# A change to a kernel

A Trainium2 kernel in raw Bass. Each change is traced through the code before it is run; then its result is given, and at the end why.

## The inputs

From the reference program:

~~~python
kernel_name = 'mk_gnn_preln_d4_gnn_r32_ae6f91'
~~~

The reference program's inputs, by name, type and shape:

~~~text
x: float32 [96, 1024]
src: int32 [1536]
dst: int32 [1536]
edge_type_5: int32 [1536]
edge_weight: float32 [1536]
L0_gnn_edge_type_weights: float32 [4]
L0_gnn_wq: float32 [1024, 1024]
L0_gnn_bq: float32 [1024]
L0_gnn_wk: float32 [1024, 1024]
L0_gnn_bk: float32 [1024]
L0_gnn_wv: float32 [1024, 1024]
L0_gnn_bv: float32 [1024]
L0_gnn_wiq: float32 [1024, 1024]
L0_gnn_biq: float32 [1024]
L0_gnn_wik: float32 [1024, 1024]
L0_gnn_bik: float32 [1024]
L0_gnn_wiv: float32 [1024, 1024]
L0_gnn_biv: float32 [1024]
L0_gnn_wo: float32 [1024, 1024]
L0_gnn_bo: float32 [1024]
L1_gnn_bias: float32 [1024]
L2_gnn_W: float32 [1024, 1024]
L2_gnn_b: float32 [1024]
L3_gnn_W1: float32 [1024, 256]
L3_gnn_b1: float32 [256]
L3_gnn_W2: float32 [256, 1024]
L3_gnn_b2: float32 [1024]
~~~

## The kernel

This version passes the check below.

~~~python
from contextlib import ExitStack
import concourse.bass as bass
from concourse import mybir
N = 96
D = 1024
H = 16
DH = D // H
MID = 256
E = 1536
P = 128
KT = D // P
EC = E // P
HALF = 512
ETYPES = 4
EPS = 1e-5
SCALE = DH ** -0.5
NEG = 1.0e30
TPC = 2
CW = TPC * D
STORED = ["q", "k", "v", "iq", "ik", "iv", "o", "W"]
STATIONARY = ["q", "k", "iq", "ik", "v", "iv"]
SPLIT = ["o", "W"]
CPL = KT // TPC
NCHUNK = len(STORED) * CPL + 2
def chunks_of(name):
    return [(name, i) for i in range(CPL)]
WHOLE = [c for name in STATIONARY for c in chunks_of(name)]
PARTED = [c for name in SPLIT for c in chunks_of(name)] + [("W1", 0), ("W2", 0)]
LOADS = WHOLE + PARTED
RAW_RING = 6
SPLIT_RING = 5
IN_FLIGHT = 3
WARM_UP = 10
KEEP_BUSY = (5, 4)
ROWS = N + 1
def gnn_kernel(nc, x, weights, bias_t, bias_rows, b1_row, edge_cols, edge_w, edge_rows, type_w, out):
    f32, f32r, bf16, i32 = (mybir.dt.float32, mybir.dt.float32r, mybir.dt.bfloat16, mybir.dt.int32)
    ALU = mybir.AluOpType
    ACT = mybir.ActivationFunctionType
    AX = mybir.AxisListType
    ctx = ExitStack()
    with ctx:
        def sb(name, shape, dt=f32):
            return ctx.enter_context(nc.sbuf_tensor(name, shape, dt))
        def sem(name):
            return ctx.enter_context(nc.semaphore(name))
        raw = sb("raw", [P, RAW_RING, CW])
        w_hi = sb("w_hi", [P, SPLIT_RING, CW], f32r)
        w_lo = sb("w_lo", [P, SPLIT_RING, CW], f32r)
        set_a, set_b = ((sb(f"{n}_hi", [P, KT, N], f32r), sb(f"{n}_lo", [P, KT, N], f32r))
                        for n in ("set_a", "set_b"))
        parts_of = {"attn": set_b, "ah2": set_a, "ah3": set_b, "ag": set_a}
        h_t = sb("h_t", [P, KT, N])
        q_t = sb("q_t", [P, KT, N])
        k_t = sb("k_t", [P, KT, N])
        xa = sb("xa", [ROWS, D])
        x_hi = sb("x_hi", [ROWS, D], f32r)
        x_lo = sb("x_lo", [ROWS, D], f32r)
        u = sb("u", [N, D])
        arena = sb("arena", [P, 4096])
        dst_oh = sb("dst_oh", [P, EC, 2, N], bf16)
        src_w = sb("src_w", [P, EC, 3, N], bf16)
        src_oh = arena[:, 0:EC * N // 2].bitcast(bf16).rearrange("p (c n) -> p c n", c=EC)
        probs = arena[0:N, 0:1536].rearrange("p (h m) -> p h m", h=H)
        q2t = arena[:, 1536:2304].rearrange("p (k n) -> p k n", k=KT)
        k2t = arena[:, 2304:3072].rearrange("p (k n) -> p k n", k=KT)
        probs_t = arena[0:N, 1536:3072].rearrange("p (h m) -> p h m", h=H)
        v2 = arena[0:N, 3072:4096]
        erow_i = arena[0:2, 1024:1024 + E].bitcast(i32)
        pick_x = sb("pick_x", [ROWS, N], f32r)
        pick_b = sb("pick_b", [DH + 1, 2, N], f32r)
        b_rows = xa[0:DH + 1, :]
        b_parts = sb("b_parts", [DH + 1, D], f32r)
        thirds = sb("thirds", [N, DH + 1])
        sum_r = sb("sum_r", [DH + 1, N], f32r)
        bt = sb("bt", [P, 6, KT])
        b1 = sb("b1", [1, MID])
        ecol_i = sb("ecol_i", [P, 3, EC], i32)
        ecol = sb("ecol", [P, 3, EC])
        ew = sb("ew", [P, EC])
        ew_parts = sb("ew_parts", [P, 3, EC], bf16)
        ew_rest = sb("ew_rest", [P, 2, EC])
        erow = arena[0:2, 3328:3328 + E // 2].bitcast(bf16)
        coef = sb("coef", [2, P], bf16)
        cell = sb("cell", [P, EC])
        later = sb("later", [P, P], bf16)
        junk = arena[:, 2560:2560 + E // 2].bitcast(bf16)
        n_later = sb("n_later", [P, EC])
        digit = sb("digit", [P, EC])
        tw = sb("tw", [P, ETYPES])
        spa = sb("spa", [P, ETYPES])
        spb = sb("spb", [P, ETYPES])
        sp = sb("sp", [P, ETYPES])
        code = sb("code", [P, EC])
        vtmp = sb("vtmp", [P, EC])
        vtmp2 = sb("vtmp2", [P, EC])
        iota_i = arena[:, 640:640 + N].bitcast(i32)
        iota = sb("iota", [P, N])
        ident = sb("ident", [P, P])
        ones = sb("ones", [P, N])
        eps_t = sb("eps_t", [P, 1])
        table = sb("table", [P, 1])
        stats = sb("stats", [N, 4, 4, 6])
        mv = sb("mv", [N, 4, 2])
        std = sb("std", [N, 4])
        rstd = sb("rstd", [N, 4])
        cnt = sb("cnt", [N, 2, N])
        deg = sb("deg", [N, 2])
        dsq = sb("dsq", [N, 2])
        dinv = sb("dinv", [N, 2])
        half_a = sb("half_a", [N, 2, N])
        a2t = sb("a2t", [N, N])
        a3t = sb("a3t", [N, N])
        a_s = sb("a_s", [N, N])
        w96t = sb("w96t", [N, N])
        mask = sb("mask", [N, N])
        cls = sb("cls", [N, N])
        cls_i = sb("cls_i", [N, N], i32)
        mtmp = sb("mtmp", [N, N])
        nmx = sb("nmx", [N, H])
        sm = sb("sm", [N, H])
        rs = sb("rs", [N, H])
        minus_mean = sm[:, 0:4]
        u1t = sb("u1t", [N, N])
        hid = u[:, 0:MID]
        ps = ctx.enter_context(nc.psum_tensor("ps", [P, 8, HALF], f32))
        def place(h):
            return 4 * (2 * (h // 8) + h % 2) + h % 8 // 2
        def v2_ps(b):
            return ps[0:N, 4 + b, MID:HALF]
        def v2_heads(b):
            return v2[:, b * MID:(b + 1) * MID]
        def yt_ps(i, b):
            return ps[:, 2 * i + b, 0:4 * N].rearrange("p (k n) -> p k n", k=4)
        PARTS = [(0, MID, MID + HALF), (1, MID + HALF, D), (2, 0, MID)]
        SL = [slice(a, b) for _, a, b in PARTS]
        def part_of(kt):
            return next(i for i, (_, a, b) in enumerate(PARTS) if a <= kt * P < b)
        def part_ps(i):
            bank, a, b = PARTS[i]
            return ps[0:N, bank, 0:b - a]
        raw_in = [sem(f"raw_in{i}") for i in range(RAW_RING)]
        hi_done = sem("hi_done")
        lo_done = sem("lo_done")
        whole_used = sem("whole_used")
        parted_used = sem("parted_used")
        consts = sem("consts")
        S = {}
        def ev(name):
            if name not in S:
                S[name] = sem(name)
            return S[name]
        y_slot = {"q": 0, "k": 1, "iq": 0, "ik": 1, "v": 0, "iv": 1}
        block = ctx.enter_context(nc.Block())
        def raw_slot(c):
            return LOADS.index(c) % RAW_RING
        def wait_raw(eng, c):
            eng.wait_ge(raw_in[raw_slot(c)], 16 * (LOADS.index(c) // RAW_RING + 1))
        def split_index(c):
            return PARTED.index(c)
        def released(c):
            name, i = c
            if i == CPL - 1:
                return ev({"o": "o_part"}[name]), {"o": 3}[name]
            return parted_used, sum(1 for n, j in PARTED[:split_index(c) + 1] if j < CPL - 1)
        def stored(c):
            name, i = c
            return NCHUNK - 2 + ["W1", "W2"].index(name) if name in ("W1", "W2") else STORED.index(name) * CPL + i
        def columns(tile):
            return slice(0, CW) if tile is None else slice(tile * D, (tile + 1) * D)
        bias_of = {"q": 0, "k": 1, "v": 2, "iq": 3, "ik": 4, "iv": 5}
        NCONST = 5 + EC
        @block.sync
        def _(sp_):
            sp_.dma_start(xa[0:N, :], x).then_inc(ev("x_in"), 16)
            for n, c in enumerate(LOADS):
                if n >= RAW_RING:
                    old = LOADS[n - RAW_RING]
                    if old in WHOLE:
                        sp_.wait_ge(whole_used, WHOLE.index(old) + 1)
                    else:
                        sp_.wait_ge(lo_done, TPC * (split_index(old) + 1))
                if IN_FLIGHT <= n < len(WHOLE):
                    wait_raw(sp_, LOADS[n - IN_FLIGHT])
                sp_.dma_start(raw[:, raw_slot(c), :], weights[stored(c)]).then_inc(raw_in[raw_slot(c)], 16)
                if c == ("iq", 1):
                    sp_.wait_ge(ev("x_parts"), 1)
                    for r in (0, 32):
                        sp_.dma_start(b_rows[r:r + 4, :], bias_rows).then_inc(ev("b_in"), 16)
                    sp_.dma_start(b_rows[DH:DH + 1, :], bias_rows[2:3, :]).then_inc(ev("b_in"), 16)
            sp_.wait_ge(ev("result"), 2)
            sp_.dma_start(out[:, MID:D], xa[0:N, MID:D]).then_inc(ev("stored0"), 16)
            sp_.wait_ge(ev("stored0"), 16)
        @block.gpsimd
        def _(pool):
            pool.iota(iota_i, pattern=[[1, N]], base=0, channel_multiplier=0).then_inc(consts, 1)
            pool.memset(ident[:], 0.0).then_inc(consts, 1)
            pool.memset(later[:], 1.0).then_inc(consts, 1)
            pool.wait_ge(consts, 3)
            pool.affine_select(out=ident[:], in_=ident[:], compare_op=ALU.not_equal, fill=1.0, base=0,
                               pattern=[[-1, P]], channel_multiplier=1).then_inc(consts, 1)
            pool.affine_select(out=later[:], in_=later[:], compare_op=ALU.is_gt, fill=0.0, base=0,
                               pattern=[[1, P]], channel_multiplier=-1).then_inc(consts, 1)
            for c in range(EC):
                pool.memset(digit[:, c:c + 1], 16.0 ** c).then_inc(consts, 1)
            pool.wait_ge(ev("ecol_f"), 1)
            step = ev("code_step")
            steps = [0]
            def chained(ins):
                steps[0] += 1
                ins.then_inc(step, 1)
                pool.wait_ge(step, steps[0])
            for t in range(ETYPES + 1):
                k = (t - 1) % ETYPES
                dst = code if t == 0 else vtmp
                chained(pool.tensor_scalar(dst[:], ecol[:, 2, :], float(t), 2.0 ** k, ALU.is_equal, ALU.mult))
                if t:
                    chained(pool.tensor_tensor(code[:], code[:], vtmp[:], ALU.add))
            pool.wait_ge(consts, NCONST)
            chained(pool.tensor_tensor(code[:], code[:], digit[:], ALU.mult))
            pool.wait_ge(ev("ew_in"), 16)
            chained(pool.tensor_copy(ew_parts[:, 0, :], ew[:]))
            chained(pool.tensor_tensor(ew_rest[:, 0, :], ew[:], ew_parts[:, 0, :], ALU.subtract))
            chained(pool.tensor_copy(ew_parts[:, 1, :], ew_rest[:, 0, :]))
            chained(pool.tensor_tensor(ew_rest[:, 1, :], ew_rest[:, 0, :], ew_parts[:, 1, :], ALU.subtract))
            chained(pool.tensor_copy(ew_parts[:, 2, :], ew_rest[:, 1, :]))
            pool.wait_ge(ev("onehots"), 2)
            for i in range(3):
                pool.tensor_tensor(src_w[:, :, i, :], src_oh,
                                   ew_parts[:, i, :].unsqueeze(2).broadcast_to((P, EC, N)),
                                   ALU.mult).then_inc(ev("edge_rows"), 1)
            pool.wait_ge(ev("last"), 1)
            chained(pool.tensor_tensor(code[:], code[:], n_later[:], ALU.mult))
            pool.tensor_tensor(dst_oh[:, :, 1, :], dst_oh[:, :, 0, :],
                               code[:].unsqueeze(2).broadcast_to((P, EC, N)), ALU.mult).then_inc(ev("edge_rows"), 1)
            pool.wait_ge(ev("present"), 1)
            pool.wait_ge(ev("classes"), 1)
            chained(pool.tensor_copy(cls[:], cls_i[:]))
            chained(pool.tensor_scalar(mask[:], mask[:], 1.0, NEG, ALU.subtract, ALU.mult))
            pool.wait_ge(ev("softplus"), 1)
            for j in range(ETYPES):
                k = (j + 1) % ETYPES
                chained(pool.tensor_scalar(mtmp[:], cls[:], float(j), sp[0:N, k:k + 1], ALU.is_equal, ALU.mult))
                last = pool.tensor_tensor(mask[:], mask[:], mtmp[:], ALU.add)
                if j < ETYPES - 1:
                    chained(last)
            last.then_inc(ev("mask"), 1)
            for b in range(4):
                pool.wait_ge(ev("row_sum"), b + 1)
                pool.tensor_tensor(probs[:, 4 * b:4 * b + 4, :], probs[:, 4 * b:4 * b + 4, :],
                                   rs[:, 4 * b:4 * b + 4].unsqueeze(2).broadcast_to((N, 4, N)),
                                   ALU.mult).then_inc(ev("normalized"), 1)
        @block.scalar
        def _(act):
            act.wait_ge(ev("eps"), 1)
            act.activation(table[:], eps_t[:], ACT.Sqrt).then_inc(ev("tables"), 1)
            act.dma_start(ecol_i[:], edge_cols).then_inc(ev("ecol_in"), 16)
            act.dma_start(erow_i, edge_rows).then_inc(ev("row_in"), 16)
            act.dma_start(tw[:], type_w).then_inc(ev("tw_in"), 16)
            act.dma_start(ew[:], edge_w).then_inc(ev("ew_in"), 16)
            act.dma_start(xa[N:ROWS, :], bias_rows[0:1, :]).then_inc(ev("rows_in"), 16)
            act.dma_start(bt[:], bias_t).then_inc(ev("bt_in"), 16)
            act.dma_start(b1[:], b1_row).then_inc(ev("b1_in"), 16)
            def split(c, tile=None):
                i = split_index(c)
                wait_raw(act, c)
                if i >= SPLIT_RING:
                    used, count = released(PARTED[i - SPLIT_RING])
                    act.wait_ge(used, count)
                s = columns(tile)
                act.activation(w_hi[:, i % SPLIT_RING, s], raw[:, raw_slot(c), s], ACT.Copy)\
                   .then_inc(hi_done, TPC if tile is None else 1)
            def leading_ps(name, tiles, per):
                for b in range(tiles // per):
                    act.wait_ge(ev(f"{name}_mm"), b + 1)
                    act.activation(parts_of[name][0][:, per * b:per * (b + 1), :],
                                   ps[:, 4 + b, 0:per * N].rearrange("p (k n) -> p k n", k=per),
                                   ACT.Copy).then_inc(ev(f"{name}_h"), 1)
            def root(i):
                act.wait_ge(ev(f"mv{i}"), 1)
                act.activation(std[:, i:i + 1], mv[:, i, 1:2], ACT.Sqrt, bias=eps_t[0:N, :]).then_inc(ev(f"std{i}"), 1)
            def centred_part(i, key):
                act.activation(minus_mean[:, i:i + 1], mv[:, i, 0:1], ACT.Copy, scale=-1.0).then_inc(ev(f"minus{i}"), 1)
                act.wait_ge(ev(f"minus{i}"), 1)
                act.activation(u[:, SL[0]], part_ps(0), ACT.Relu, bias=minus_mean[:, i:i + 1]).then_inc(ev(f"u0_{key}"), 1)
            root(0)
            act.wait_ge(ev("row_in"), 16)
            act.activation(erow, erow_i, ACT.Copy).then_inc(ev("erow"), 1)
            act.wait_ge(ev("tr_h"), 2)
            act.wait_ge(ev("h_t"), 1)
            act.activation(h_t[:, 4:8, :], ps[:, 3, 0:4 * N].rearrange("p (k n) -> p k n", k=4),
                           ACT.Copy).then_inc(ev("h_t"), 1)
            act.wait_ge(ev("neg_abs"), 1)
            act.activation(spb[:], spa[:], ACT.Exp).then_inc(ev("sp_exp"), 1)
            act.wait_ge(ev("sp_exp"), 1)
            act.activation(sp[:], spb[:], ACT.Ln, bias=1.0).then_inc(ev("sp_ln"), 1)
            act.wait_ge(ev("x_in"), 16)
            act.wait_ge(ev("rows_in"), 16)
            act.activation(x_hi[:], xa[:], ACT.Copy).then_inc(ev("x_hi"), 1)
            act.wait_ge(ev("deg"), 2)
            act.activation(dsq[:], deg[:], ACT.Sqrt).then_inc(ev("dsq"), 1)
            act.wait_ge(ev("dsq"), 1)
            act.activation(table[:], eps_t[:], ACT.Exp).then_inc(ev("tables"), 1)
            act.wait_ge(ev("b_in"), 48)
            act.activation(b_parts[:], b_rows, ACT.Copy).then_inc(ev("b_hi"), 1)
            for b in range(4):
                act.wait_ge(ev("row_max"), b + 1)
                for k in range(4):
                    h = 4 * b + k
                    last = act.activation(probs[:, h, :], probs[:, h, :], ACT.Exp, bias=nmx[:, h:h + 1], scale=-1.0,
                                          accum_out=sm[:, h:h + 1])
                last.then_inc(ev("exps"), 1)
            split(("o", 0))
            split(("o", 1))
            for b in range(4):
                act.wait_ge(ev("probs_tr"), b + 1)
                if b == 3:
                    act.wait_ge(ev("a2_sum"), 1)
                act.activation(probs_t[:, 4 * b:4 * b + 4, :],
                               ps[0:N, 4 + b, 0:4 * N].rearrange("p (h m) -> p h m", h=4),
                               ACT.Copy).then_inc(ev("probs_t"), 1)
            split(("o", 2))
            for b in (0, 2):
                act.wait_ge(ev("v2_tr"), b + 1)
                act.activation(v2_heads(b), v2_ps(b), ACT.Copy).then_inc(ev(f"v2_{b}"), 1)
            leading_ps("attn", KT, 2)
            split(("o", 3))
            split(("W", 0))
            split(("W", 1))
            act.wait_ge(ev("tables"), 2)
            act.activation(table[:], eps_t[:], ACT.Sqrt).then_inc(ev("tables"), 1)
            split(("W", 2))
            root(1)
            act.wait_ge(ev("w96_mm"), 1)
            act.activation(w96t[:], ps[0:N, 5, 0:N], ACT.Copy).then_inc(ev("w96t"), 1)
            act.wait_ge(ev("tr_u1"), 1)
            act.activation(u1t[:], ps[0:N, 4, 0:N], ACT.Copy).then_inc(ev("u1t"), 1)
            root(2)
            centred_part(2, "ah2")
            leading_ps("ah2", KT, 2)
            split(("W", 3))
            split(("W1", 0))
            split(("W2", 0))
            root(3)
            centred_part(3, "ah3")
            leading_ps("ah3", KT, 2)
            act.wait_ge(ev("hid_mm"), 1)
            for k in range(2):
                s = slice(k * P, (k + 1) * P)
                act.activation(hid[:, s], ps[0:N, 3, s], ACT.Relu).then_inc(ev("hid"), 1)
            leading_ps("ag", 2, 1)
            act.wait_ge(ev("result"), 3)
            act.dma_start(out[:, 0:MID], xa[0:N, 0:MID]).then_inc(ev("stored1"), 16)
            act.wait_ge(ev("stored1"), 16)
        @block.vector
        def _(dve):
            done = sem("dve_chain")
            chain = [0]
            def link(ins):
                chain[0] += 1
                ins.then_inc(done, 1)
                dve.wait_ge(done, chain[0])
            def split(c, tile=None):
                i = split_index(c)
                dve.wait_ge(hi_done, TPC * i + (TPC if tile is None else tile + 1))
                s = columns(tile)
                dve.tensor_tensor(w_lo[:, i % SPLIT_RING, s], raw[:, raw_slot(c), s],
                                  w_hi[:, i % SPLIT_RING, s].bitcast(f32), ALU.subtract)\
                   .then_inc(lo_done, TPC if tile is None else 1)
            def add_bias(name, dst, blocks=(0, 1)):
                for b in blocks:
                    if b == 0:
                        dve.wait_ge(ev(f"{name}_low"), 1)
                    else:
                        dve.wait_ge(whole_used, CPL * (STATIONARY.index(name) + 1))
                    dve.tensor_tensor(dst[:, 4 * b:4 * b + 4, :], yt_ps(y_slot[name], b),
                                      bt[:, bias_of[name], 4 * b:4 * b + 4].unsqueeze(2).broadcast_to((P, 4, N)),
                                      ALU.add).then_inc(ev(f"{name}_t"), 1)
            def rest_ps(name, tiles, per):
                for b in range(tiles // per):
                    s = slice(per * b, per * (b + 1))
                    hi, lo = parts_of[name]
                    dve.wait_ge(ev(f"{name}_h"), b + 1)
                    dve.tensor_tensor(lo[:, s, :], ps[:, 4 + b, 0:per * N].rearrange("p (k n) -> p k n", k=per),
                                      hi[:, s, :].bitcast(f32), ALU.subtract).then_inc(ev(f"{name}_l"), 1)
            def bn(i, seg, xt):
                return dve.bn_stats(stats[:, i, seg, :], xt)
            def aggregate(i, nseg):
                dve.bn_aggr(mv[:, i, :], stats[:, i, 0:nseg, :]).then_inc(ev(f"mv{i}"), 1)
            def reciprocal_std(i):
                dve.wait_ge(ev(f"std{i}"), 1)
                link(dve.reciprocal(rstd[:, i:i + 1], std[:, i:i + 1]))
            dve.memset(eps_t[:], EPS).then_inc(ev("eps"), 1)
            dve.memset(ones[:], 1.0).then_inc(ev("ones"), 1)
            link(dve.memset(thirds[:], 0.0))
            link(dve.memset(thirds[:, 2:DH:32], 1.0))
            dve.memset(thirds[:, DH:DH + 1], 1.0).then_inc(ev("thirds"), 1)
            link(dve.memset(coef[:], 1.0))
            dve.memset(coef[0:1, :], float(N)).then_inc(ev("coef"), 1)
            dve.wait_ge(ev("x_in"), 16)
            link(bn(0, 0, xa[0:N, 0:HALF]))
            link(bn(0, 1, xa[0:N, HALF:D]))
            aggregate(0, 2)
            dve.wait_ge(consts, 1)
            link(dve.tensor_copy(iota[:], iota_i))
            dve.wait_ge(ev("mv0"), 1)
            for hf in range(2):
                s = slice(hf * HALF, (hf + 1) * HALF)
                if hf:
                    reciprocal_std(0)
                    dve.wait_ge(consts, 5)
                    dve.tensor_scalar(a_s[:], ident[0:N, 0:N], rstd[:, 0:1], None, ALU.mult).then_inc(ev("scale0"), 1)
                dve.tensor_scalar(u[:, s], xa[0:N, s], mv[:, 0, 0:1], 0.0, ALU.subtract, ALU.max).then_inc(ev("h0"), 1)
            def one_hots(oh, k):
                dve.tensor_tensor(oh, iota[:].unsqueeze(1).broadcast_to((P, EC, N)),
                                  ecol[:, k, :].unsqueeze(2).broadcast_to((P, EC, N)),
                                  ALU.is_equal).then_inc(ev("onehots"), 1)
            dve.wait_ge(ev("tr_h"), 1)
            dve.tensor_copy(h_t[:, 0:4, :], ps[:, 2, 0:4 * N].rearrange("p (k n) -> p k n", k=4)).then_inc(ev("h_t"), 1)
            dve.wait_ge(ev("ecol_in"), 16)
            dve.tensor_copy(ecol[:], ecol_i[:]).then_inc(ev("ecol_f"), 1)
            dve.wait_ge(ev("ecol_f"), 1)
            dve.wait_ge(ev("erow"), 1)
            one_hots(src_oh, 0)
            one_hots(dst_oh[:, :, 0, :], 1)
            dve.wait_ge(ev("tw_in"), 16)
            link(dve.tensor_scalar(spa[:], tw[:], -1.0, None, ALU.mult))
            dve.tensor_tensor(spa[:], spa[:], tw[:], ALU.min).then_inc(ev("neg_abs"), 1)
            link(dve.tensor_scalar(vtmp2[:], ecol[:, 0, :], float(N), None, ALU.mult))
            link(dve.tensor_tensor(cell[:], vtmp2[:], ecol[:, 1, :], ALU.add))
            dve.wait_ge(ev("cells"), 1)
            dve.wait_ge(consts, NCONST)
            cells_ps = ps[:, 5:8, :].rearrange("p b n -> p (b n)")
            for c in range(EC):
                s = slice(P * c, P * c + P)
                dve.scalar_tensor_tensor(out=junk[:, s], in0=cells_ps[:, s], scalar=cell[:, c:c + 1], in1=later[:],
                                         op0=ALU.is_equal, op1=ALU.mult, accum_out=n_later[:, c:c + 1])\
                   .then_inc(ev("counted"), 1)
            dve.wait_ge(ev("counted"), EC)
            dve.tensor_scalar(n_later[:], n_later[:], 0.0, None, ALU.is_equal).then_inc(ev("last"), 1)
            dve.wait_ge(ev("sp_ln"), 1)
            link(dve.tensor_scalar(spa[:], tw[:], 0.0, None, ALU.max))
            dve.tensor_tensor(sp[:], sp[:], spa[:], ALU.add).then_inc(ev("softplus"), 1)
            dve.wait_ge(ev("bt_in"), 16)
            add_bias("q", q_t)
            dve.wait_ge(ev("x_hi"), 1)
            dve.tensor_tensor(x_lo[:], xa[:], x_hi[:].bitcast(f32), ALU.subtract).then_inc(ev("x_parts"), 1)
            dve.tensor_tensor(pick_x[:], ident[0:ROWS, 0:N], ident[0:ROWS, N:N + 1].broadcast_to((ROWS, N)),
                              ALU.add).then_inc(ev("x_parts"), 1)
            for i, r in ((0, 1), (1, 3)):
                dve.tensor_tensor(pick_b[:, i, :], ident[0:DH + 1, r:r + 1].broadcast_to((DH + 1, N)),
                                  ident[0:DH + 1, 32 + r:33 + r].broadcast_to((DH + 1, N)),
                                  ALU.add).then_inc(ev("x_parts"), 1)
            add_bias("k", k_t)
            dve.wait_ge(ev("graph_mm"), 1)
            dve.tensor_tensor(cnt[:, 0, :], ps[0:N, 5, 0:N], ident[0:N, 0:N], ALU.add).then_inc(ev("cnt0"), 1)
            link(dve.scalar_tensor_tensor(out=cls[:], in0=ident[0:N, 0:N], scalar=0.5, in1=ps[0:N, 5, N:2 * N],
                                          op0=ALU.mult, op1=ALU.max))
            dve.tensor_scalar(mask[:], cls[:], 0.0, None, ALU.is_gt).then_inc(ev("present"), 1)
            dve.tensor_scalar(cls_i[:], cls[:].bitcast(i32), 23, 3, ALU.logical_shift_right, ALU.bitwise_and)\
               .then_inc(ev("classes"), 1)
            dve.wait_ge(ev("cnt0"), 1)
            dve.tensor_reduce(deg[:, 0:1], cnt[:, 0, :], AX.X, ALU.add).then_inc(ev("deg"), 1)
            add_bias("iq", q2t)
            dve.wait_ge(ev("cnt_tr"), 1)
            link(dve.tensor_copy(cnt[:, 1, :], ps[0:N, 5, 2 * N:3 * N]))
            dve.tensor_reduce(deg[:, 1:2], cnt[:, 1, :], AX.X, ALU.add).then_inc(ev("deg"), 1)
            dve.wait_ge(ev("dsq"), 1)
            link(dve.reciprocal(dinv[:], dsq[:]))
            for i in range(2):
                dve.tensor_scalar(half_a[:, i, :], cnt[:, i, :], dinv[:, i:i + 1], None,
                                  ALU.mult).then_inc(ev("half_a"), 1)
            dve.wait_ge(ev("b_hi"), 1)
            dve.tensor_tensor(b_parts[32:36, :], b_rows[32:36, :], b_parts[32:36, :].bitcast(f32),
                              ALU.subtract).then_inc(ev("b_lo"), 1)
            add_bias("ik", k2t)
            dve.wait_ge(ev("half_tr"), 2)
            dve.tensor_scalar(a2t[:], ps[0:N, 3, 0:N], dinv[:, 0:1], None, ALU.mult).then_inc(ev("adjacency"), 1)
            dve.tensor_scalar(a3t[:], ps[0:N, 3, N:2 * N], dinv[:, 1:2], None, ALU.mult).then_inc(ev("adjacency"), 1)
            dve.wait_ge(ev("mask"), 1)
            def row_maximum(b):
                s = slice(4 * b, 4 * b + 4)
                dve.wait_ge(ev("scores"), b + 1)
                link(dve.scalar_tensor_tensor(out=probs[:, s, :],
                                              in0=ps[0:N, 4 + b, 0:4 * N].rearrange("p (h m) -> p h m", h=4),
                                              scalar=-SCALE, in1=mask[:].unsqueeze(1).broadcast_to((N, 4, N)),
                                              op0=ALU.mult, op1=ALU.subtract))
                dve.tensor_reduce(nmx[:, s], probs[:, s, :], AX.X, ALU.min).then_inc(ev("row_max"), 1)
            def reciprocal_sum(b):
                s = slice(4 * b, 4 * b + 4)
                dve.wait_ge(ev("exps"), b + 1)
                dve.reciprocal(rs[:, s], sm[:, s]).then_inc(ev("row_sum"), 1)
            for b in range(4):
                row_maximum(b)
            for b in range(4):
                reciprocal_sum(b)
            add_bias("v", k_t)
            dve.wait_ge(ev("probs_tr"), 4)
            link(dve.tensor_copy(sum_r[:], ps[0:DH + 1, 7, 4 * N:5 * N]))
            dve.tensor_tensor(sum_r[DH:DH + 1, :], ps[DH:DH + 1, 7, 4 * N:5 * N], sum_r[DH:DH + 1, :].bitcast(f32),
                              ALU.subtract).then_inc(ev("a2_sum"), 1)
            for i in range(2):
                split(("o", i))
            add_bias("iv", q_t)
            for b in (1, 3):
                dve.wait_ge(ev("v2_tr"), b + 1)
                dve.tensor_copy(v2_heads(b), v2_ps(b)).then_inc(ev(f"v2_{b}"), 1)
            rest_ps("attn", KT, 2)
            split(("o", 2))
            split(("o", 3))
            split(("W", 0))
            for i in range(3):
                dve.wait_ge(ev("o_part"), i + 1)
                bn(1, i, part_ps(i)).then_inc(ev("stats1"), 1)
            dve.wait_ge(ev("stats1"), 3)
            aggregate(1, 3)
            dve.wait_ge(ev("mv1"), 1)
            dve.tensor_scalar(u[:, 0:N], part_ps(2)[:, 0:N], mv[:, 1, 0:1], 0.0, ALU.subtract, ALU.max)\
               .then_inc(ev("u1"), 1)
            reciprocal_std(1)
            dve.tensor_scalar(a_s[:], ident[0:N, 0:N], rstd[:, 1:2], None, ALU.mult).then_inc(ev("as_l1"), 1)
            dve.wait_ge(ev("l1b_mm"), 1)
            bn(2, 0, part_ps(0))
            dve.wait_ge(ev("l1b_mm"), 2)
            bn(2, 1, part_ps(1))
            dve.wait_ge(ev("x2"), 1)
            link(bn(2, 2, part_ps(2)))
            def norm_and_scale(i, at, key):
                aggregate(i, 3)
                dve.wait_ge(ev(f"mv{i}"), 1)
                for part in (2, 1):
                    dve.tensor_scalar(u[:, SL[part]], part_ps(part), mv[:, i, 0:1], 0.0, ALU.subtract, ALU.max)\
                       .then_inc(ev(f"u{part}_{key}"), 1)
                    if part == 2:
                        reciprocal_std(i)
                        dve.tensor_scalar(a_s[:], at[:], rstd[:, i:i + 1], None, ALU.mult).then_inc(ev(f"as_{key}"), 1)
            norm_and_scale(2, a2t, "ah2")
            rest_ps("ah2", KT, 2)
            for i in (1, 2):
                split(("W", i))
            for t in range(TPC):
                split(("W", 3), t)
            split(("W1", 0))
            for i in range(3):
                dve.wait_ge(ev("W_part"), i + 1)
                link(bn(3, i, part_ps(i)))
            norm_and_scale(3, a3t, "ah3")
            rest_ps("ah3", KT, 2)
            split(("W2", 0))
            rest_ps("ag", 2, 1)
            for i in range(3):
                dve.wait_ge(ev("W2_part"), i + 1)
                dve.tensor_copy(xa[0:N, SL[i]], part_ps(i)).then_inc(ev("result"), 1)
        @block.tensor
        def _(pe):
            def mm(o, l, r, start, stop, shared=False):
                return pe.matmul(o, l, r, start=start, stop=stop, skip_group_check=shared)
            def wait_split(c, tile):
                pe.wait_ge(lo_done, TPC * split_index(c) + tile + 1)
            def operands(c, z):
                i = split_index(c)
                hi = w_hi[:, i % SPLIT_RING, :].rearrange("p (t n) -> p t n", t=TPC)
                lo = w_lo[:, i % SPLIT_RING, :].rearrange("p (t n) -> p t n", t=TPC)
                zh, zl = parts_of[z]
                return [(zh, hi), (zh, lo), (zl, hi)]
            def weights_stay(name, ci, z):
                c = (name, ci)
                wait_raw(pe, c)
                w = raw[:, raw_slot(c), :].rearrange("p (t n) -> p t n", t=TPC)
                def columns_of(ot, t):
                    kt = TPC * ci + t
                    for half in range(2):
                        r = slice(DH * half, DH * half + DH)
                        o = ot * P + DH * half
                        last = mm(ps[r, 2 * y_slot[name] + ot // 4, ot % 4 * N:ot % 4 * N + N], w[:, t, o:o + DH],
                                  z[:, kt, :], kt == 0 and ot % 4 == 0, kt == KT - 1, shared=True)
                    return last
                if ci < CPL - 1:
                    for t in range(TPC):
                        for ot in range(KT):
                            last = columns_of(ot, t)
                else:
                    for ot in range(KT):
                        for t in range(TPC):
                            last = columns_of(ot, t)
                        if ot == KT // 2 - 1:
                            last.then_inc(ev(f"{name}_low"), 1)
                last.then_inc(whole_used, 1)
            def chunk(c, z, outs):
                pairs = operands(c, z)
                for t in range(TPC):
                    wait_split(c, t)
                    kt = TPC * c[1] + t
                    for pi, (zp, w) in enumerate(pairs):
                        for acc, a, b in outs:
                            last = mm(acc, zp[:, kt, :], w[:, t, a:b], False, False, shared=True)
                last.then_inc(parted_used, 1)
            def last_chunks(chunks, z, outs, part_done):
                for oi, (acc, a, b) in enumerate(outs):
                    for c in chunks:
                        pairs = operands(c, z)
                        for t in range(TPC):
                            if oi == 0:
                                wait_split(c, t)
                            kt = TPC * c[1] + t
                            for pi, (zp, w) in enumerate(pairs):
                                stop = c == chunks[-1] and t == TPC - 1 and pi == len(pairs) - 1
                                last = mm(acc, zp[:, kt, :], w[:, t, a:b], False, stop, shared=True)
                        if oi == len(outs) - 1 and c != chunks[-1]:
                            last.then_inc(parted_used, 1)
                    last.then_inc(part_done, 1)
            def keep_busy(n):
                for _ in range(n):
                    mm(ps[:, 6, 0:P], ident[:], ident[:], True, True)
            def pair_of_halves(bank, k, rows, kt):
                for half in range(2):
                    r = slice(DH * half, DH * half + DH)
                    c0 = kt * P + DH * half
                    last = mm(ps[r, bank, k * N:(k + 1) * N], rows[:, c0:c0 + DH], a_s[:], True, True)
                return last
            pe.wait_ge(consts, 5)
            keep_busy(WARM_UP)
            pe.wait_ge(ev("scale0"), 1)
            for b in range(2):
                pe.wait_ge(ev("h0"), b + 1)
                for k in range(4):
                    kt = 4 * b + k
                    last = pair_of_halves(2 + b, k, u, kt)
                last.then_inc(ev("tr_h"), 1)
            pe.wait_ge(ev("h_t"), 1)
            weights_stay("q", 0, h_t)
            pe.wait_ge(ev("coef"), 1)
            pe.wait_ge(ev("erow"), 1)
            for b in range(3):
                last = mm(ps[:, 5 + b, :], coef[:], erow[:, b * HALF:(b + 1) * HALF], True, True)
            last.then_inc(ev("cells"), 1)
            weights_stay("q", 1, h_t)
            pe.wait_ge(ev("h_t"), 2)
            for ci in range(2, CPL):
                weights_stay("q", ci, h_t)
            for ci in range(CPL):
                weights_stay("k", ci, h_t)
            pe.wait_ge(ev("counted"), EC)
            pe.wait_ge(ev("edge_rows"), 4)
            for c in range(EC):
                last = mm(ps[0:N, 5, 0:2 * N], src_oh[:, c, :], dst_oh[:, c, :, :].rearrange("p a n -> p (a n)"),
                          c == 0, c == EC - 1)
            last.then_inc(ev("graph_mm"), 1)
            pe.wait_ge(ev("q_t"), 2)
            weights_stay("iq", 0, q_t)
            for ci in range(1, CPL):
                weights_stay("iq", ci, q_t)
            pe.wait_ge(ev("k_t"), 2)
            for ci in range(2):
                weights_stay("ik", ci, k_t)
            pe.wait_ge(ev("present"), 1)
            pe.transpose(ps[0:N, 5, 2 * N:3 * N], cnt[:, 0, :], ident[0:N, 0:N]).then_inc(ev("cnt_tr"), 1)
            for ci in range(2, CPL):
                weights_stay("ik", ci, k_t)
            pe.wait_ge(ev("iq_t"), 2)
            weights_stay("v", 0, h_t)
            pe.wait_ge(ev("half_a"), 2)
            pe.wait_ge(ev("ik_t"), 2)
            for i in range(2):
                pe.transpose(ps[0:N, 3, i * N:(i + 1) * N], half_a[:, i, :], ident[0:N, 0:N]).then_inc(ev("half_tr"), 1)
            for pair in range(2):
                for k in range(4):
                    for odd in range(2):
                        kt = 4 * pair + k
                        r = slice(DH * odd, DH * odd + DH)
                        last = mm(ps[0:N, 4 + 2 * pair + odd, k * N:(k + 1) * N], q2t[r, kt, :], k2t[r, kt, :], True, True)
                        if k == 3:
                            last.then_inc(ev("scores"), 1)
            for ci in range(1, CPL):
                weights_stay("v", ci, h_t)
            def transpose_probs(banks):
                for b in banks:
                    pe.wait_ge(ev("normalized"), b + 1)
                    for k in range(4):
                        last = pe.transpose(ps[0:N, 4 + b, k * N:(k + 1) * N], probs[:, 4 * b + k, :], ident[0:N, 0:N])
                    last.then_inc(ev("probs_tr"), 1)
            def attention(blocks):
                for b in blocks:
                    pe.wait_ge(ev(f"v2_{b}"), 1)
                    for k in range(4):
                        h = 4 * b + k
                        r = slice(DH * (h % 2), DH * (h % 2) + DH)
                        c0 = (k // 2) * N
                        last = mm(ps[r, 4 + b, c0:c0 + N], v2[:, h * DH:(h + 1) * DH], probs_t[:, place(h), :], True, True)
                    last.then_inc(ev("attn_mm"), 1)
            pe.wait_ge(ev("v_t"), 1)
            pe.wait_ge(ev("adjacency"), 2)
            for ci in range(2):
                weights_stay("iv", ci, k_t)
            transpose_probs(range(3))
            pe.wait_ge(ev("thirds"), 1)
            mm(ps[0:DH + 1, 7, 4 * N:5 * N], thirds[:], a2t[:], True, True)
            transpose_probs((3,))
            pe.wait_ge(ev("v_t"), 2)
            for ci in range(2, CPL):
                weights_stay("iv", ci, k_t)
            def transpose_v2(blocks):
                pe.wait_ge(ev("probs_t"), 4)
                for b in blocks:
                    pe.wait_ge(ev("iv_t"), b // 2 + 1)
                    for k in range(2):
                        last = pe.transpose(v2_ps(b)[:, k * P:(k + 1) * P], q_t[:, 2 * b + k, :], ident[:])
                    last.then_inc(ev("v2_tr"), 1)
            def into_parts(rows, of, parts, start=False):
                for i in parts:
                    _, c0, c1 = PARTS[i]
                    last = mm(part_ps(i), rows, of[:, c0:c1], start, False, shared=True)
                return last
            def residual_layer(name, z, blocks, part_done):
                outs = [(part_ps(i), a, b) for i, (_, a, b) in enumerate(PARTS)]
                for ci in range(CPL - 2):
                    pe.wait_ge(blocks, ci + 1)
                    chunk((name, ci), z, outs)
                pe.wait_ge(blocks, CPL)
                last_chunks([(name, 2), (name, 3)], z, outs, part_done)
            pe.wait_ge(ev("x_parts"), 4)
            into_parts(pick_x[:], x_hi, range(2), start=True)
            into_parts(pick_x[:], x_lo, range(2))
            pe.wait_ge(ev("iv_t"), 1)
            into_parts(pick_x[:], x_hi, (2,), start=True)
            into_parts(pick_x[:], x_lo, (2,))
            pe.wait_ge(ev("a2_sum"), 1)
            transpose_v2(range(4))
            attention(range(4))
            residual_layer("o", "attn", ev("attn_l"), ev("o_part"))
            def edge_weights(chunks):
                for c in chunks:
                    for i in range(3):
                        last = mm(ps[0:N, 5, 0:N], dst_oh[:, c, 0, :], src_w[:, c, i, :],
                                  c == 0 and i == 0, c == EC - 1 and i == 2)
                return last
            pe.wait_ge(ev("b_lo"), 1)
            pe.wait_ge(ev("stats1"), 1)
            into_parts(pick_b[:, 0, :], b_parts, (0,)).then_inc(ev("l1b_mm"), 1)
            edge_weights(range(EC)).then_inc(ev("w96_mm"), 1)
            pe.wait_ge(ev("as_l1"), 1)
            mm(ps[0:N, 4, 0:N], u[:, 0:N], a_s[:], True, True).then_inc(ev("tr_u1"), 1)
            into_parts(pick_b[:, 0, :], b_parts, (1,)).then_inc(ev("l1b_mm"), 1)
            into_parts(pick_b[:, 0, :], b_parts, (2,))
            pe.wait_ge(ev("u1t"), 1)
            pe.wait_ge(ev("w96t"), 1)
            mm(part_ps(2)[:, 0:N], u1t[:], w96t[:], False, False, shared=True).then_inc(ev("x2"), 1)
            keep_busy(KEEP_BUSY[0])
            def aggregation(key):
                pe.wait_ge(ev(f"as_{key}"), 1)
                for b in range(4):
                    for k in range(2):
                        kt = 2 * b + k
                        pe.wait_ge(ev(f"u{part_of(kt)}_{key}"), 1)
                        last = pair_of_halves(4 + b, k, u, kt)
                    last.then_inc(ev(f"{key}_mm"), 1)
            pe.wait_ge(ev("u2_ah2"), 1)
            into_parts(sum_r[:], b_parts, (2,))
            aggregation("ah2")
            into_parts(sum_r[:], b_parts, range(2))
            residual_layer("W", "ah2", ev("ah2_l"), ev("W_part"))
            pe.wait_ge(ev("b1_in"), 16)
            mm(ps[0:N, 3, 0:MID], ones[0:1, :], b1[:], True, False)
            keep_busy(KEEP_BUSY[1])
            aggregation("ah3")
            i = split_index(("W1", 0))
            hi_z, lo_z = parts_of["ah3"]
            for kt in range(KT):
                if kt % 4 == 0:
                    wait_split(("W1", 0), kt // 4)
                if kt % 2 == 0:
                    pe.wait_ge(ev("ah3_l"), kt // 2 + 1)
                s = slice(kt * MID, (kt + 1) * MID)
                hi, lo = w_hi[:, i % SPLIT_RING, s], w_lo[:, i % SPLIT_RING, s]
                mm(ps[0:N, 3, 0:MID], hi_z[:, kt, :], hi, False, False)
                mm(ps[0:N, 3, 0:MID], hi_z[:, kt, :], lo, False, False)
                last = mm(ps[0:N, 3, 0:MID], lo_z[:, kt, :], hi, False, kt == KT - 1)
            last.then_inc(ev("hid_mm"), 1)
            into_parts(pick_b[:, 1, :], b_parts, range(3))
            for k in range(2):
                pe.wait_ge(ev("hid"), k + 1)
                mm(ps[:, 4 + k, 0:N], hid[:, k * P:(k + 1) * P], a3t[:], True, True).then_inc(ev("ag_mm"), 1)
            for t in range(TPC):
                wait_split(("W2", 0), t)
            (zh, hi), (_, lo), (zl, _) = operands(("W2", 0), "ag")
            for n, (_, a, b) in enumerate(PARTS):
                for t in range(TPC):
                    pe.wait_ge(ev("ag_h"), t + 1)
                    for w in (hi, lo):
                        mm(part_ps(n), zh[:, t, :], w[:, t, a:b], False, False, shared=True)
                for t in range(TPC):
                    pe.wait_ge(ev("ag_l"), t + 1)
                    last = mm(part_ps(n), zl[:, t, :], hi[:, t, a:b], False, t == TPC - 1, shared=True)
                last.then_inc(ev("W2_part"), 1)
def kernel(**inputs):
    import numpy as np
    import concourse.bacc as bacc
    from concourse.bass_utils import run_bass_kernel_spmd
    a = {k: np.asarray(v) for k, v in inputs.items()}
    def chunks(w_kn):
        k, n = w_kn.shape
        return w_kn.reshape(k // (TPC * P), TPC, P, n).transpose(0, 2, 1, 3).reshape(-1, P, TPC * n)
    full = ["L0_gnn_wq", "L0_gnn_wk", "L0_gnn_wv", "L0_gnn_wiq", "L0_gnn_wik", "L0_gnn_wiv", "L0_gnn_wo", "L2_gnn_W"]
    w1 = a["L3_gnn_W1"].reshape(KT, P, MID).transpose(1, 0, 2).reshape(1, P, CW)
    weights = np.ascontiguousarray(np.concatenate([chunks(a[n].T) for n in full] + [w1, chunks(a["L3_gnn_W2"])]))
    cols = ["L0_gnn_bq", "L0_gnn_bk", "L0_gnn_bv", "L0_gnn_biq", "L0_gnn_bik", "L0_gnn_biv"]
    bias_t = np.ascontiguousarray(np.stack([a[n].reshape(KT, P).T for n in cols], axis=1))
    bias_rows = np.stack([a[n] for n in ("L0_gnn_bo", "L1_gnn_bias", "L2_gnn_b", "L3_gnn_b2")])
    edge_cols = np.ascontiguousarray(np.stack([a[n].reshape(EC, P).T for n in ("src", "dst", "edge_type_5")], axis=1))
    arrays = {
        "x": a["x"], "weights": weights, "bias_t": bias_t, "bias_rows": bias_rows,
        "b1_row": a["L3_gnn_b1"].reshape(1, MID), "edge_cols": edge_cols,
        "edge_w": np.ascontiguousarray(a["edge_weight"].reshape(EC, P).T),
        "edge_rows": np.ascontiguousarray(np.stack([a["src"], a["dst"]])),
        "type_w": np.ascontiguousarray(np.broadcast_to(a["L0_gnn_edge_type_weights"], (P, ETYPES))),
    }
    nc = bacc.Bacc("TRN2", target_bir_lowering=False, num_devices=1)
    aps = [nc.dram_tensor(n, v.shape, mybir.dt.from_np(v.dtype), kind="ExternalInput").ap() for n, v in arrays.items()]
    out = nc.dram_tensor("out", (N, D), mybir.dt.float32, kind="ExternalOutput").ap()
    gnn_kernel(nc, *aps, out)
    r = run_bass_kernel_spmd(nc, [arrays], core_ids=[0])
    return r.results[0]["out"]
~~~

## The check

Each version is built for the chip and then run in the instruction-level simulator with its race detector on. The run must end, and the outputs must be finite and agree with the reference within bounds. A version can fail by a data race, a semaphore race, a deadlock, NaN or inf, wrong values, a read of memory that it has not written, or a refusal by the build. The simulator fills memory that was never written with NaN and refuses most reads of bytes that still belong to an earlier tile.

## Change 1, to the kernel above

~~~diff
--- before.py
+++ after.py
@@ -30,7 +30,7 @@
 RAW_RING = 6
 SPLIT_RING = 5
 IN_FLIGHT = 3
-WARM_UP = 10
+WARM_UP = 15
 KEEP_BUSY = (5, 4)
 ROWS = N + 1
 def gnn_kernel(nc, x, weights, bias_t, bias_rows, b1_row, edge_cols, edge_w, edge_rows, type_w, out):
@@ -126,6 +126,8 @@
         ps = ctx.enter_context(nc.psum_tensor("ps", [P, 8, HALF], f32))
         def place(h):
             return 4 * (2 * (h // 8) + h % 2) + h % 8 // 2
+        def h_ps(b):
+            return ps[:, 2 + b, 0:2 * N].rearrange("p (k n) -> p k n", k=2)
         def v2_ps(b):
             return ps[0:N, 4 + b, MID:HALF]
         def v2_heads(b):
@@ -172,7 +174,9 @@
         NCONST = 5 + EC
         @block.sync
         def _(sp_):
-            sp_.dma_start(xa[0:N, :], x).then_inc(ev("x_in"), 16)
+            for hf in range(2):
+                s = slice(hf * HALF, (hf + 1) * HALF)
+                sp_.dma_start(xa[0:N, s], x[:, s]).then_inc(ev(f"x_in{hf}"), 16)
             for n, c in enumerate(LOADS):
                 if n >= RAW_RING:
                     old = LOADS[n - RAW_RING]
@@ -286,15 +290,15 @@
             root(0)
             act.wait_ge(ev("row_in"), 16)
             act.activation(erow, erow_i, ACT.Copy).then_inc(ev("erow"), 1)
-            act.wait_ge(ev("tr_h"), 2)
-            act.wait_ge(ev("h_t"), 1)
-            act.activation(h_t[:, 4:8, :], ps[:, 3, 0:4 * N].rearrange("p (k n) -> p k n", k=4),
-                           ACT.Copy).then_inc(ev("h_t"), 1)
+            for b in (2, 3):
+                act.wait_ge(ev("tr_h"), b + 1)
+                act.activation(h_t[:, 2 * b:2 * b + 2, :], h_ps(b), ACT.Copy).then_inc(ev("h_tb"), 1)
             act.wait_ge(ev("neg_abs"), 1)
             act.activation(spb[:], spa[:], ACT.Exp).then_inc(ev("sp_exp"), 1)
             act.wait_ge(ev("sp_exp"), 1)
             act.activation(sp[:], spb[:], ACT.Ln, bias=1.0).then_inc(ev("sp_ln"), 1)
-            act.wait_ge(ev("x_in"), 16)
+            for hf in range(2):
+                act.wait_ge(ev(f"x_in{hf}"), 16)
             act.wait_ge(ev("rows_in"), 16)
             act.activation(x_hi[:], xa[:], ACT.Copy).then_inc(ev("x_hi"), 1)
             act.wait_ge(ev("deg"), 2)
@@ -397,9 +401,9 @@
             dve.memset(thirds[:, DH:DH + 1], 1.0).then_inc(ev("thirds"), 1)
             link(dve.memset(coef[:], 1.0))
             dve.memset(coef[0:1, :], float(N)).then_inc(ev("coef"), 1)
-            dve.wait_ge(ev("x_in"), 16)
-            link(bn(0, 0, xa[0:N, 0:HALF]))
-            link(bn(0, 1, xa[0:N, HALF:D]))
+            for hf in range(2):
+                dve.wait_ge(ev(f"x_in{hf}"), 16)
+                link(bn(0, hf, xa[0:N, hf * HALF:(hf + 1) * HALF]))
             aggregate(0, 2)
             dve.wait_ge(consts, 1)
             link(dve.tensor_copy(iota[:], iota_i))
@@ -415,8 +419,9 @@
                 dve.tensor_tensor(oh, iota[:].unsqueeze(1).broadcast_to((P, EC, N)),
                                   ecol[:, k, :].unsqueeze(2).broadcast_to((P, EC, N)),
                                   ALU.is_equal).then_inc(ev("onehots"), 1)
-            dve.wait_ge(ev("tr_h"), 1)
-            dve.tensor_copy(h_t[:, 0:4, :], ps[:, 2, 0:4 * N].rearrange("p (k n) -> p k n", k=4)).then_inc(ev("h_t"), 1)
+            for b in range(2):
+                dve.wait_ge(ev("tr_h"), b + 1)
+                dve.tensor_copy(h_t[:, 2 * b:2 * b + 2, :], h_ps(b)).then_inc(ev("h_ta"), 1)
             dve.wait_ge(ev("ecol_in"), 16)
             dve.tensor_copy(ecol[:], ecol_i[:]).then_inc(ev("ecol_f"), 1)
             dve.wait_ge(ev("ecol_f"), 1)
@@ -618,24 +623,25 @@
                     c0 = kt * P + DH * half
                     last = mm(ps[r, bank, k * N:(k + 1) * N], rows[:, c0:c0 + DH], a_s[:], True, True)
                 return last
-            pe.wait_ge(consts, 5)
-            keep_busy(WARM_UP)
+            pe.wait_ge(ev("ones"), 1)
+            for _ in range(WARM_UP):
+                mm(ps[0:N, 6, 0:N], ones[:], ones[:], True, True)
             pe.wait_ge(ev("scale0"), 1)
-            for b in range(2):
-                pe.wait_ge(ev("h0"), b + 1)
-                for k in range(4):
-                    kt = 4 * b + k
-                    last = pair_of_halves(2 + b, k, u, kt)
+            for b in range(4):
+                pe.wait_ge(ev("h0"), b // 2 + 1)
+                for k in range(2):
+                    last = pair_of_halves(2 + b, k, u, 2 * b + k)
                 last.then_inc(ev("tr_h"), 1)
-            pe.wait_ge(ev("h_t"), 1)
+            pe.wait_ge(ev("h_ta"), 1)
             weights_stay("q", 0, h_t)
+            pe.wait_ge(ev("h_tb"), 2)
             pe.wait_ge(ev("coef"), 1)
             pe.wait_ge(ev("erow"), 1)
             for b in range(3):
                 last = mm(ps[:, 5 + b, :], coef[:], erow[:, b * HALF:(b + 1) * HALF], True, True)
             last.then_inc(ev("cells"), 1)
+            pe.wait_ge(ev("h_ta"), 2)
             weights_stay("q", 1, h_t)
-            pe.wait_ge(ev("h_t"), 2)
             for ci in range(2, CPL):
                 weights_stay("q", ci, h_t)
             for ci in range(CPL):
~~~

### Trace

1. The hunks in order.
- `WARM_UP` goes from 10 to 15.
- New `h_ps(b)`: bank 2+b, columns 0:192, as 2 blocks of 96.
- Sync: the load of `xa[0:N]` becomes two DMAs of 512 columns, on `x_in0` and `x_in1`.
- ACT: one copy of `h_t[:, 4:8]` from bank 3 becomes two copies from banks 4 and 5, on `h_tb`. The wait on `h_t` is gone, and `x_hi` waits on both x semaphores.
- DVE: each `bn` waits on its own half. The copy of `h_t[:, 0:4]` becomes two copies from banks 2 and 3, on `h_ta`.
- PE: the warm-up waits on `ones` rather than `consts` 5 and multiplies `ones` into `ps[0:96, 6, 0:96]`. The transposes fill four banks, and the waits around `weights_stay("q", ...)` move.

2. The x load. For hf=0, `xa[0:96, 0:512]` is written from `x[:, 0:512]` with `x_in0` += 16. For hf=1, columns 512:1024 go with `x_in1` += 16. Each DMA has its own semaphore, so 16 means that all of that half has landed. The Trainium skill's DMA page warns that two DMAs in flight on one semaphore can satisfy a wait early; here the names differ.

Which reads lie behind which wait? `bn(0, 0)` follows `x_in0` and `bn(0, 1)` follows `x_in1`. The `u` computations come later on DVE, after both waits. ACT's `x_hi` reads all 97 rows after `x_in0`, `x_in1` and `rows_in`. DVE's `x_lo` follows `x_hi`. The printed code has no remaining use of the old `x_in`.

The later overwrite of `xa` through `b_rows` waits for `x_parts` 1. That increment sits on `x_lo`, which itself follows `x_hi` and the linked `bn` reads. What of DVE's `u` reads of `xa`? Both carry `h0`, and PE waits for `h0` 2 before the transposes of b=2 and b=3. The q path leads from there to `q_t`, while DVE issues in order and `x_lo` follows a long run of waits, among them `tr_h`, which depends on `h0` 2 only from its third count. DVE now waits on `tr_h` 1 and 2 only, but for the second half there is also another chain: `add_bias("q")` waits for `q_low`, which PE raises after `h_tb` 2, after `tr_h` 4, after `h0` 2. `x_lo` comes after that, so the order holds.

3. The warm-up. `dve.memset(ones[:], 1.0).then_inc(ev("ones"), 1)` writes all [128, 96] in fp32. PE waits for 1. Stationary [128, 96] and moving [128, 96] give [96, 96], which matches `ps[0:N, 6, 0:N]`: 384 bytes in one bank, legal shapes and dtype. Trips 0 to 14 overwrite the same block with start and stop both true. Nobody reads bank 6 before `cells` fills it with start true, and PE writes complete in program order.

Removing `pe.wait_ge(consts, 5)` could expose `ident`. The next PE reads of `ident` are the transpose of `cnt` and the later ones. DVE does `wait_ge(consts, 5)` before the `a_s` instruction that increments `scale0`, and PE waits for `scale0` before any of them. `ident` is therefore ordered through DVE.

4. The transposes, for b=0..3. `h0` thresholds are b // 2 + 1 = 1, 1, 2, 2.
- b=0: kt 0 and 1, u columns 0:256, bank 2, `tr_h` 1.
- b=1: kt 2 and 3, u columns 256:512, bank 3, `tr_h` 2.
- b=2: kt 4 and 5, u columns 512:768, bank 4, `tr_h` 3.
- b=3: kt 6 and 7, u columns 768:1024, bank 5, `tr_h` 4.
The first half of `u` is columns 0:512, so `h0` 1 is enough for b=0 and b=1. Within a bank, k=1 ends at column 192, which is what `h_ps` reads. The two halves write partitions 0:64 and 64:128, so all 128 are written.

5. Bank conflicts. DVE reads bank 2 after `tr_h` 1 while PE writes banks 3, 4, 5. It reads bank 3 after `tr_h` 2 while PE writes 4 and 5. ACT reads bank 4 after `tr_h` 3 while PE writes 5, and bank 5 after `tr_h` 4. DVE and ACT never share a bank here. `weights_stay("q", 0)` writes banks 0 and 1 (`y_slot` 0), so it meets neither reader.

`cells` writes banks 5, 6, 7. Could ACT still be reading bank 5? `pe.wait_ge(ev("h_tb"), 2)` stands before the three matmuls, so no. The k products write banks 2 and 3, and `h_ta` 2 was waited for before q chunk 1, so DVE has finished there too. Bank 4 is free after `h_tb` 2, before the scores.

6. The `h_t` data. q chunk 0 reads kt 0, 1: `h_ta` 1 is the first DVE copy, `h_t[:, 0:2]`. q chunk 1 reads kt 2, 3 and sits after `h_ta` 2. q chunks 2 and 3 read kt 4..7, after `h_tb` 2. The later k and v passes come behind those same waits.

Could a count be met by the wrong instruction? `h_ta` has only the two DVE copies and `h_tb` only the two ACT copies, each queue strict FIFO. `tr_h` has PE alone.

7. The removed ACT wait on `h_t` 1. It ordered ACT's increment after DVE's on the shared semaphore; with two names that is unnecessary. ACT's next inputs have their own waits: `neg_abs` for `spa`, `sp_exp` for `spb`. No buffer relied on it.

8. Deadlock. DVE needs `tr_h` 1 and 2; PE needs `scale0` and `h0`, both issued earlier on DVE. `scale0` needs `std0` from ACT's `root(0)`, which needs `mv0` only. ACT's `erow` needs its own DMA, then `tr_h` 3 and 4, which PE raises without any copy. PE then waits for `h_ta` 1, `h_tb` 2, `coef`, `erow` and `h_ta` 2, none of which waits on `cells`. DVE waits for `cells` only later. No cycle forms.

9. Names. `h_ta` and `h_tb` match no generated `{name}_t`, `{name}_h` or `{name}_l`. Two semaphores more is a small growth, and no SBUF is added.

10. Weighing. No fault was found. The riskiest new access is ACT's read of bank 5 beside the `cells` matmuls, closed by `pe.wait_ge(ev("h_tb"), 2)`; next is the lost direct wait for `ident`, closed by `scale0`. The version is expected to pass.

Verdict before the run: it passes the check (chance of passing: 95 in 100).

### Result

The version passed the check. It also gave the right result on a Trainium2 chip.

## Why change 1 passed

A near version failed with a data race:

~~~text
RaceCondition: Single-core race (core 0)
READ(h_t) without proper synchronization with prior op WRITE(h_t) which is DVE instruction #17, but this READ is only synchronized with DVE instructions through #16.
Prior Instruction I-413 : DVE TensorCopy wait:S[tr_h]>=2 out=[dt.float32@h_t_set+192:[[768, 128], [1, 192]]] in=[dt.float32@ps_set+1536:[[4096, 128], [1, 192]]]  update:S[h_ta]++1
Current Instruction I-715 :  PE Matmult wait:S[raw_in1]>=16 out=[dt.float32@ps_set:[[4096, 64], [1, 96]]] in=[dt.float32@h_t_set+192:[[768, 128], [1, 96]], dt.float32@raw_set+2048:[[12288, 128], [1, 64]]] start_tensor_calc=False stop_tensor_calc=False tile_size=(128, 64) tile_position=(0, 0) 
~~~

From that version to this one:

~~~diff
--- before.py
+++ after.py
@@ -641,6 +641,6 @@
                 last = mm(ps[:, 5 + b, :], coef[:], erow[:, b * HALF:(b + 1) * HALF], True, True)
             last.then_inc(ev("cells"), 1)
+            pe.wait_ge(ev("h_ta"), 2)
             weights_stay("q", 1, h_t)
-            pe.wait_ge(ev("h_ta"), 2)
             for ci in range(2, CPL):
                 weights_stay("q", ci, h_t)
~~~

The easiest place to break is q chunk 1. Change 1 splits the old single DVE copy of `h_t[:, 0:4, :]` in two, so `pe.wait_ge(ev("h_ta"), 1)` covers only kt 0 and 1. `weights_stay("q", 1, h_t)` reads kt 2 and 3, which the second copy writes. Only `pe.wait_ge(ev("h_ta"), 2)`, placed before that call, covers it.

The near version had this wait after the call. Its message names the pair: I-413, the DVE copy with `wait:S[tr_h]>=2`, writes `h_t_set+192` for 192 elements (kt 2 and 3). I-715, the matmul behind `S[raw_in1]>=16`, reads `h_t_set+192` with weights at `raw_set+2048`, the second raw slot. PE was ordered with DVE only through #16, and the copy is #17.

The waits already standing between the two chunks, `h_tb` 2, `coef` and `erow`, do not follow that copy: the first and last come from ACT, and `coef` is raised by DVE earlier. The rule comes from the code and the message: a count of 1 on a two-copy semaphore orders only the first copy.

The old single `h_t` copy covered kt 0 to 3 with one count.

Bank 5 is the other risk. `pe.wait_ge(ev("h_tb"), 2)` puts ACT's read before the `cells` matmuls; removing it is not run.

The trace in hindsight. The forecast was right. Step 6 decided it: chunk 1 reads kt 2 and 3 and "sits after `h_ta` 2", exactly the order that the near version lacked. Recounted: `h0` thresholds 1, 1, 2, 2; four `tr_h` counts; banks 2 to 5; 192 columns each; a net two semaphores more. The pass settles the doubts on bank 5 in step 5, `ident` behind `scale0` in step 3, and deadlock in step 8. Step 10 ranked the bank 5 read as riskiest, while the near version broke on `h_t` kt 2; step 6 had already closed that. No step rested on left-out lines.

To carry over. When one copy with one increment is split into several, list for each consumer call which slices it reads and check that its wait, at its place in the queue, reaches the count of the copy that writes the last of them.
